# A change to a kernel

A Trainium2 kernel in raw Bass. Each change is traced through the code before it is run; then its result is given, and at the end why.

## The inputs

From the reference program:

~~~python
kernel_name = 'mk_gnn_ffn_d2_gnn_r8_2f459b'
~~~

The reference program's inputs, by name, type and shape:

~~~text
x: float32 [6250, 256]
src: int32 [200000]
dst: int32 [200000]
L0_gnn_W: float32 [256, 256]
L0_gnn_attn_l: float32 [4, 64]
L0_gnn_attn_r: float32 [4, 64]
L0_gnn_bias: float32 [256]
L0_ffn_gate_w: float32 [256, 8]
L0_ffn_gate_b: float32 [8]
L0_ffn_w1: float32 [8, 256, 1024]
L0_ffn_b1: float32 [8, 1024]
L0_ffn_w2: float32 [8, 1024, 256]
L0_ffn_b2: float32 [8, 256]
L1_gnn_W0: float32 [256, 256]
L1_gnn_b0: float32 [256]
L1_gnn_g0: float32 [256]
L1_gnn_bt0: float32 [256]
L1_gnn_W1: float32 [256, 256]
L1_gnn_b1: float32 [256]
L1_gnn_g1: float32 [256]
L1_gnn_bt1: float32 [256]
L1_ffn_Wr: float32 [256, 8]
L1_ffn_br: float32 [8]
L1_ffn_ln_g: float32 [8, 256]
L1_ffn_ln_b: float32 [8, 256]
L1_ffn_W1: float32 [8, 256, 1024]
L1_ffn_b1: float32 [8, 1024]
L1_ffn_W2: float32 [8, 1024, 256]
L1_ffn_b2: float32 [8, 256]
~~~

## The kernel

This version passes the check below. Parts that the changes do not touch are left out, as marked.

~~~python
import math
from contextlib import ExitStack
import numpy as np
import concourse.bass as bass
from concourse import mybir
F32 = mybir.dt.float32
I32 = mybir.dt.int32
BF16 = mybir.dt.bfloat16
F16 = mybir.dt.float16
ALU = mybir.AluOpType
ACT = mybir.ActivationFunctionType
AX_X = mybir.AxisListType.X
RMAX = bass.bass_isa.ReduceOp.max
P = 128
D = 256
KC = D // P
N = 6250
NT = math.ceil(N / P)
LAST = N - (NT - 1) * P
TB = 7
NG = NT // TB
# ... lines 22 to 29 left out
UN = 8
# ... lines 31 to 39 left out
AW = 264
# ... lines 41 to 44 left out
FC = FF // P
# ... lines 46 to 56 left out
VT = math.ceil((N + (E - 1) // VB) / P)
# ... lines 58 to 79 left out
def wait(eng, sem, value):
    if isinstance(value, int) and value <= 0:
        return
    eng.wait_ge(sem, value)
# ... lines 84 to 87 left out
class Chain:
    def __init__(self, eng, sem):
        self.eng, self.sem, self.n = eng, sem, 0
    def __call__(self, ins):
        self.n += 1
        ins.then_inc(self.sem, 1)
        self.eng.wait_ge(self.sem, self.n)
def build(nc, x, src, dst, g0_w, g0_al, g0_ar, g0_bias, f0_gw, f0_gb, f0_w1, f0_b1, f0_w2, f0_b2,
# ... lines 96 to 103 left out
    x_kept = nc.dram_tensor("x_kept", [NT * P, D], F32).ap()
# ... lines 105 to 107 left out
    def rows(a, lo, hi):
        return a[lo * P:hi * P, :].rearrange("(t p) d -> p t d", p=P)
    with ExitStack() as ctx:
# ... lines 111 to 114 left out
        def sem(name):
            taken.append(nc.alloc_semaphore(name=name))
            return taken[-1]
        def reuse_semaphores():
            nc.clear_and_free_semaphores(taken)
            taken.clear()
            nc.all_engine_barrier()
        psum_all = ctx.enter_context(nc.psum_tensor("banks", [P, 8 * 512], F32))
        psum = [psum_all[:, i * 512:(i + 1) * 512] for i in range(8)]
        xres = sb("xres", [P, NT, D])
        xflat = xres[:, :, :].rearrange("p t d -> p (t d)")
# ... lines 126 to 131 left out
        acc = acc_flat.rearrange("p (t d) -> p t d", t=NT)
# ... lines 133 to 140 left out
        bias_bc = room(D)
# ... lines 142 to 160 left out
        parts_flat = parts.rearrange("p t k d -> p (t k d)")
# ... lines 162 to 166 left out
        x_back = arena[:, 0:NT * D].rearrange("p (t d) -> p t d", t=NT)
        ident = sb("ident", [P, P])
        ones = sb("ones", [P, P])
        tri = sb("tri", [P, P])
        iota_n = sb("iota_n", [P, P])
        rings = sb("rings", [P, TB * (D + AW)])
        y_ring = rings[:, 0:TB * D].rearrange("p (t d) -> p t d", t=TB)
        yt_ring = sb("yt_ring", [P, 3, D])
        stage_flat = rings[:, TB * D:]
        stage = stage_flat.rearrange("p (t d) -> p t d", t=TB)
        onehot_t = stage_flat[:, 0:RB * P].bitcast(BF16).rearrange("p (u j n) -> p u j n", u=RB, j=2)
        hmid = rings[:, 0:2 * FF].rearrange("p (s c n) -> p s c n", s=2, c=FC)
        x_in = rings[:, 2 * FF:2 * FF + 2 * D].rearrange("p (s d) -> p s d", s=2)
        y_out = rings[:, 2 * FF + 2 * D:2 * FF + 4 * D].rearrange("p (s d) -> p s d", s=2)
        b1_sb = sb("b1_sb", [P, NE, FC])
        lg_sb = sb("lg_sb", [P, KC, NE])
# ... lines 183 to 188 stand in the diff
        dis = sb("dis", [P, NT])
        small = sb("small", [P, 64])
        eps = sb("eps", [P, 1])
        tile_one = sb("tile_one", [P, 1])
        valid = sb("valid", [P, NT])
        gate_w = sb("gate_w", [P, KC, NE])
        gate_b = sb("gate_b", [P, NE])
# ... lines 196 to 204 left out
        ident16 = sb("ident16", [P, P], BF16)
# ... lines 206 to 212 left out
        def own(a, v):
            return a[:, bass.ds(v, 1)]
        k_c, k_x, k_pad = sem("k_c"), sem("k_x"), sem("k_pad")
        with nc.Block() as block:
            @block.gpsimd
            def _(pool):
                link = Chain(pool, k_c)
# ... lines 220 to 224 left out
                link(pool.memset(ones[:, :], 1.0))
                link(pool.affine_select(out=tri[:, :], in_=ones[:, :], compare_op=ALU.is_ge, fill=0.0,
# ... lines 227 to 231 left out
                link(pool.memset(eps[:, :], LN_EPS))
                link(pool.affine_select(out=tile_one[:, :], in_=ones[:, 0:1], compare_op=ALU.is_ge, fill=0.0,
                                        base=-1, pattern=[[0, 1]], channel_multiplier=1))
                link(pool.memset(valid[:, :], 1.0))
                link(pool.affine_select(out=valid[:, NT - 1:NT], in_=ones[:, 0:1], compare_op=ALU.is_ge, fill=0.0,
                                        base=LAST - 1, pattern=[[0, 1]], channel_multiplier=-1))
                link(pool.memset(xres[:, NT - 1, :], 0.0))
# ... lines 239 to 256 left out
        q_in, q_c, q_pe, q_g, q_t, q_o, q_v, q_z, q_zero = (sem(n) for n in
            ("q_in", "q_c", "q_pe", "q_g", "q_t", "q_o", "q_v", "q_z", "q_zero"))
        HB = NBP // 2
        def count_plan():
# ... lines 261 to 313 left out
            in_, c_, v_, pe_, g_ = (sem("count_" + n) for n in ("in", "c", "v", "pe", "g"))
# ... lines 315 to 322 left out
            def count_dve(dve):
# ... lines 324 to 372 left out
                    for g in range(WG):
                        lo = (g * P + UW - 1) // UW
                        n = height(g) // UW
                        first = 1 if g == 0 else 0
# ... lines 377 to 421 left out
            def fetch_pairs(pool):
                    for k in range(BK):
                        for a, table in ((src_i, src_pad), (dst_i, dst_pad)):
                            pool.indirect_dma_start(out=by_pair(a)[:, k, :], out_offset=None,
                                                    in_=table.rearrange("(b e) -> b e", e=CH),
                                                    in_offset=bass.IndirectOffsetOnAxis(ap=cidx[:, k:k + 1], axis=0)
                                                    ).then_inc(g_, 16)
                    pool.wait_ge(g_, 32 * BK)
            def attend():
                v_, pe_, t_ = (sem("cook_" + n) for n in ("v", "pe", "t"))
# ... lines 432 to 464 left out
                hot, done, copied, zeroed = (sem("fill_" + n) for n in ("hot", "done", "copied", "zeroed"))
                clear = sem("clear")
# ... lines 467 to 534 left out
                s_oh, s_t, s_ht, s_b, s_z, s_w, s_m, s_a, s_acc, s_c, s_one = (
                    sem(tag + "_" + n) for n in ("oh", "t", "ht", "b", "z", "w", "m", "a", "acc", "c", "one"))
# ... lines 537 to 605 left out
                def walk_dve(dve):
# ... lines 607 to 649 left out
                        def body(i):
                            tile = tiles_of(dve, i, mybir.EngineType.DVE, tpack)
                            for u in range(UN):
                                two = (u + 2 < UN or not final(i)) and (i + (u + 2) // UN, (u + 2) % UN)
# ... lines 654 to 711 left out
                    def _(dve):
                        cook_dve(dve)
                        fill_dve(dve)
                        walk_dve(dve)
                    @block.gpsimd
                    def _(pool):
                        fetch_edges(pool)
                    @block.sync
                    def _(sp):
                        keep_sp(sp)
                        walk_sp(sp)
                    @block.tensor
                    def _(pe):
                        cook_pe(pe)
                        fill_pe(pe)
                        walk_pe(pe)
                    @block.scalar
                    def _(act):
                        fill_act(act)
                        walk_act(act)
# ... lines 732 to 756 left out
        with nc.Block() as block:
            @block.sync
            def _(sp):
# ... lines 760 to 762 left out
                for t in range(0, NT - 1, 8):
                    sp.dma_start(xres[:, t:t + 8, :], rows(x, t, t + 8)).then_inc(k_x, 16)
                sp.dma_start(xres[0:LAST, NT - 1, :], x[(NT - 1) * P:N, :]).then_inc(k_x, 16)
                sp.wait_ge(q_z, 1)
                for t in range(0, TILES1, TB):
                    n = min(TB, TILES1 - t)
                    sp.dma_start(rows(expert_in, t, t + n), zeros[:, 0:n, :]).then_inc(q_zero, 16)
# ... lines 770 to 793 left out
            def _(dve):
# ... lines 795 to 832 left out
                for k in range(PCH):
                    dve.tensor_copy(cooked[:, 0, k, :], raw[:, 0, k, :]).then_inc(q_v, 1)
                    dve.tensor_scalar(cooked[:, 1, k, :], raw[:, 1, k, :], lowcol[:, k:k + 1], None,
                                      ALU.subtract).then_inc(q_v, 1)
# ... lines 837 to 868 left out
        def row_stats(tag, sync=None):
            s_st, s_v, s_sq = sem(tag + "_st"), sem(tag + "_v"), sem(tag + "_sq")
            t_a, t_b, var = lnt[:, 3, :], lnt[:, 4, :], lnt[:, 5, :]
            with nc.Block() as block:
                if sync:
                    @block.sync
                    def _(sp):
                        sync(sp)
                @block.vector
                def _(dve):
                    with dve.Fori(0, NG) as i:
                        for u in range(TB):
                            t = i * TB + u
                            dve.bn_stats(stats[:, bass.ds(t, 1), :], xflat[:, bass.ds(t * D, D)]).then_inc(s_st, 1)
# ... lines 883 to 892 left out
                    dve.wait_ge(s_sq, 1)
# ... lines 894 to 897 left out
                def _(act):
                    act.wait_ge(s_v, 6)
                    act.activation(t_a, var, ACT.Sqrt, bias=eps[:, 0:1]).then_inc(s_sq, 1)
        def project(tag, width, w_sb, rows_of, evac, load, n_load, before=None, n_before=0, store=None, gather=None):
            s = {n: sem(tag + "_" + n) for n in ("w", "y", "t", "yt", "f", "e", "b", "q", "h")}
            s["out"] = [sem(f"{tag}_out{u}") for u in range(TB)]
            with nc.Block() as block:
                @block.sync
                def _(sp):
                    load(sp, s["w"])
                    if store:
                        rolled(sp, NG, lambda i: [store(sp, s, i, u) for u in range(TB)])
                        for u in range(TB):
                            sp.wait_ge(s["out"][u], 16 * NG)
                if gather:
                    @block.gpsimd
                    def _(pool):
                        gather(pool)
# ... lines 916 to 927 left out
                def _(act):
                    rows = rows_of.get("act")
                    def fill(eng, s, k, u):
                        wait(eng, s["t"], k - TB + 1)
                        rows(eng, s, k, u)
                    def body(i):
                        for u in range(TB):
                            if rows:
                                rows_ahead(act, fill, i, u)
                            if "act" in evac:
                                evac["act"](act, s, i, u)
                    if rows:
                        for u in range(AHEAD):
                            fill(act, s, u, u)
                    groups(act, body)
                @block.vector
                def _(dve):
                    rows = rows_of.get("dve")
                    if before:
                        before(dve, s)
                    def transposed(i, u):
                        k = i * TB + u
                        dve.wait_ge(s["t"], k + 1)
                        wait(dve, s["f"], k - 1)
                        dve.tensor_copy(yt_ring[:, TURN[u], :], psum[TURN[u]][:, 0:D]).then_inc(s["yt"], 1)
                    def body(i):
                        for u in range(TB):
                            if rows:
                                rows_ahead(dve, rows, i, u)
                            transposed(i, u)
                            if "dve" in evac:
                                if u:
                                    evac["dve"](dve, s, i, u - 1)
                                elif not (isinstance(i, int) and i == 0):
                                    evac["dve"](dve, s, i - 1, TB - 1)
                    if rows:
                        for u in range(AHEAD):
                            rows(dve, s, u, u)
                    groups(dve, body)
                    if "dve" in evac:
                        evac["dve"](dve, s, NG - 1, TB - 1)
                @block.tensor
                def _(pe):
                    pe.wait_ge(s["w"], n_load)
                    wait(pe, s["b"], n_before)
                    def turn(i, u):
                        k = i * TB + u
                        pe.wait_ge(s["y"], k + 1)
                        wait(pe, s["yt"], k - 1)
                        for c in range(KC):
                            last = pe.transpose(psum[TURN[u]][:, c * P:(c + 1) * P],
                                                cols(y_ring[:, u, :], c), ident[:, :])
                        last.then_inc(s["t"], 1)
                    def product(i, u):
                        k = i * TB + u
                        pe.wait_ge(s["yt"], k + 1)
                        wait(pe, s["e"], k - 1)
# ... lines 985 to 988 left out
                    def body(i):
                        for u in range(TB):
                            turn(i, u)
                            if u:
                                product(i, u - 1)
                            elif not (isinstance(i, int) and i == 0):
                                product(i - 1, TB - 1)
                    groups(pe, body)
                    product(NG - 1, TB - 1)
# ... lines 998 to 1006 stand in the diff
            half = VT // 2
            def steps(eng, body):
                body(0)
                body(1)
                with eng.Fori(2, half) as i:
                    body(i)
            with nc.Block() as block:
# ... lines 1014 to 1019 stand in the diff
                            wait(sp, o_pe, t - 1)
                            sp.dma_start(a_ring[:, u, :, :].rearrange("p a n -> p (a n)"),
                                         counts[bass.ds(t * P, P), :]).then_inc(s_a[u], 16)
                    steps(sp, body)
                @block.tensor
                def _(pe):
                    def rows_of(r, u):
                        pe.wait_ge(o_v, r + 2)
                        pe.wait_ge(o_c, r + 1)
# ... lines 1029 to 1039 stand in the diff
                        wait(pe, o_v, t - 1)
                        for a in range(NT):
                            for k in range(3):
                                last = pe.matmul(psum[u][:, 0:D], a_ring[:, u, a, :], parts[:, a, k, :],
# ... lines 1044 to 1049 stand in the diff
                            tile(i, u)
                    steps(pe, body)
                    rows_of(VT - 2, 0)
                @block.scalar
                def _(act):
                    def body(i):
                        for u in range(2):
                            t = 2 * i + u
# ... lines 1058 to 1063 stand in the diff
                    flat = real_of[:, :, :].rearrange("p k t -> p (k t)")
                    def choose(r, u):
                        wait(dve, o_r, r - 1)
# ... lines 1067 to 1090 stand in the diff
                "p (j h n) -> p j h n", j=2, h=HEADS)
            hot, low = onehot[:, 0, :, :], onehot[:, 1, :, :]
            found = small[:, 0:2 * HEADS].rearrange("p (j h) -> p j h", j=2)
            ops = 3 + 2 * HEADS + 4
            def is_wide(eng):
                return eng.value_load(wide[0:1, 0:1], min_val=0, max_val=1) > 0
            with nc.Block() as block:
                @block.sync
                def _(sp):
                    with sp.If(is_wide(sp)):
                        sp.dma_start(src_sb, src_cols).then_inc(f_in, 16)
                        sp.dma_start(dst_sb, dst_cols).then_inc(f_in, 16)
                @block.gpsimd
                def _(pool):
                    with pool.If(is_wide(pool)):
                        with pool.Fori(0, PAIRS) as n:
                            pool.wait_ge(f_v, ops * n + 2)
                            pool.sem_inc(f_go, 1)
                            for j in range(2):
                                pool.indirect_dma_start(out=got[:, 0, j, 0:AW], out_offset=None, in_=table0,
                                                        in_offset=bass.IndirectOffsetOnAxis(
                                                            ap=idx_ring[:, j:j + 1], axis=0)).then_inc(f_g, 16)
                @block.vector
                def _(dve):
                    def pair(n, own_, t):
                        at = [1]
                        def link(ins):
                            ins.then_inc(f_v, 1)
                            at[0] += 1
                            dve.wait_ge(f_v, ops * n + at[0])
                        link(dve.tensor_copy(idx_ring[:, 0:2], src_sb[:, bass.ds(2 * own_, 2)]))
                        link(dve.tensor_tensor(hot, iota_n[:, :].unsqueeze(1).broadcast_to([P, 2, P]),
                                               dst_sb[:, bass.ds(2 * own_, 2)].unsqueeze(2).broadcast_to([P, 2, P]),
# ... lines 1124 to 1140 left out
                    with dve.If(is_wide(dve)):
# ... lines 1142 to 1144 left out
                        with dve.Fori(0, STEPS) as i:
# ... lines 1146 to 1152 left out
                def _(pe):
                    with pe.If(is_wide(pe)):
                        with pe.Fori(0, PAIRS) as n:
                            pe.wait_ge(f_v, ops * n + 4 + 2 * HEADS)
                            for j in range(2):
                                for h in range(HEADS):
                                    last = pe.transpose(cols(psum[j], h), masked[:, j, h, :], ident[:, :])
                            last.then_inc(f_t, 1)
        row_stats("ln0", lambda sp: (sp.wait_ge(q_zero, 16 * math.ceil(TILES1 / TB)), sp.wait_ge(q_o, 32)))
        def load_gat(sp, s):
            sp.dma_start(wraw, g0_w.rearrange("(c k) n -> k c n", c=KC)).then_inc(s, 16)
            for a, v in enumerate((g0_al, g0_ar)):
                sp.dma_start(attn[:, a, :], v.rearrange("h d -> (h d)").partition_broadcast(P)).then_inc(s, 16)
# ... lines 1166 to 1174 left out
        def gat_out_act(act, s, i, u):
            k = i * TB + u
            act.wait_ge(s["f"], k + 1)
            wait(act, s["out"][u], 16 * i)
            act.copy(er_flat[:, bass.ds(k * 8, HEADS)], psum[3 + TURN[u]][:, GW:AW])
            act.copy(stage[:, u, 0:GW], psum[3 + TURN[u]][:, 0:GW]).then_inc(s["e"], 1)
        def gat_out_dve(dve, s, i, u):
            k = i * TB + u
            xs = xflat[:, bass.ds(k * D, D)]
            dve.tensor_tensor(xs, xs, y_ring[:, u, :], ALU.add).then_inc(s["h"], 1)
            dve.wait_ge(s["e"], k + 1)
            dve.tensor_copy(el_flat[:, bass.ds(k * HEADS, HEADS)], stage[:, u, D:GW]).then_inc(s["b"], 1)
            dve.tensor_scalar(stage[:, u, GW:AW], stage[:, u, D:GW], 0.2, None, ALU.mult).then_inc(s["q"], 1)
        def gat_store(sp, s, i, u):
            k = i * TB + u
            sp.wait_ge(s["q"], k + 1)
            sp.dma_start(table0[bass.ds(k * P, P), :], stage[:, u, :]).then_inc(s["out"][u], 16)
        el_flat = el_all.rearrange("p t n -> p (t n)")
        er_flat = er_u.rearrange("p t n -> p (t n)")
        def gat_rows(act, s, t, u):
            wait(act, s["h"], t - TB + 1)
# ... lines 1196 to 1199 left out
        m_v, m_p = sem("m_v"), sem("m_p")
        with nc.Block() as block:
            @block.gpsimd
            def _(pool):
                pool.wait_ge(m_v, 3)
                pool.partition_all_reduce(small[:, 8:16], small[:, 0:8], P, RMAX).then_inc(m_p, 1)
                pool.wait_ge(m_p, 1)
            @block.vector
            def _(dve):
                link = Chain(dve, m_v)
                by_head = el_all.rearrange("p t n -> p n t")
                link(dve.tensor_reduce(small[:, 0:4], by_head, AX_X, ALU.max))
                link(dve.tensor_reduce(small[:, 4:8], by_head, AX_X, ALU.min))
                link(dve.tensor_scalar(small[:, 4:8], small[:, 4:8], -1.0, None, ALU.mult))
                dve.wait_ge(m_p, 1)
                link(dve.tensor_tensor(small[:, 16:20], small[:, 8:12], small[:, 12:16], ALU.add))
                link(dve.tensor_reduce(small[:, 20:21], small[:, 16:20], AX_X, ALU.max))
                link(dve.tensor_scalar(wide[:, :], small[0:1, 20:21], SPAN, None, ALU.is_gt))
                link(dve.tensor_copy(peak, small[:, 8:12].unsqueeze(1).broadcast_to([P, NT, HEADS])))
        own_peaks()
        b_v = sem("b_v")
        with nc.Block() as block:
            @block.vector
            def _(dve):
                link = Chain(dve, b_v)
                er, low = er_u[:, :, 0:4], er_u[:, :, 4:8]
                link(dve.tensor_tensor(el_all, er, peak, ALU.add))
                link(dve.scalar_tensor_tensor(out=peak, in0=el_all, scalar=0.2, in1=el_all,
                                              op0=ALU.mult, op1=ALU.max))
                link(dve.scalar_tensor_tensor(out=low, in0=er, scalar=0.2, in1=peak, op0=ALU.mult, op1=ALU.subtract))
                link(dve.tensor_tensor(er, er, peak, ALU.subtract))
                for k in range(3):
                    link(dve.tensor_copy(er_parts[:, :, k, :], er_u[:, :, :]))
                    if k < 2:
                        link(dve.tensor_tensor(er_u[:, :, :], er_u[:, :, :], er_parts[:, :, k, :], ALU.subtract))
# ... lines 1235 to 1237 left out
        a_v, a_s, a_in = sem("a_v"), sem("a_s"), sem("a_in")
        halves = [stage[:, :, 0:D], y_ring]
        biased, added = [], []
        with nc.Block() as block:
            @block.sync
            def _(sp):
                sp.dma_start(bias_bc, g0_bias.partition_broadcast(P)).then_inc(a_in, 16)
                sp.dma_start(gate_w[:, :, :], f0_gw.rearrange("(c k) n -> k c n", c=KC)).then_inc(a_in, 16)
                sp.dma_start(gate_b[:, :], f0_gb.partition_broadcast(P)).then_inc(a_in, 16)
                sp.wait_ge(a_in, 48)
            @block.vector
            def _(dve):
                link = Chain(dve, a_v)
                den = acc[:, :, D:GW]
                def add_exp(g):
                    xs = xres[:, g * TB:(g + 1) * TB, :]
# ... lines 1254 to 1262 left out
                dve.wait_ge(a_in, 48)
                for g in range(NG):
                    t0, t1 = g * TB, (g + 1) * TB
                    a, xs = acc[:, t0:t1, 0:D], xres[:, t0:t1, :]
# ... lines 1267 to 1276 left out
            def _(act):
                act.wait_ge(a_v, 3)
                act.activation(lnt[:, 4, :], lnt[:, 3, :], ACT.Sqrt).then_inc(a_s, 1)
                for g in range(NG):
                    act.wait_ge(a_v, max(biased[g], added[g - 2] if g >= 2 else 0))
                    act.activation(halves[g % 2], acc[:, g * TB:(g + 1) * TB, 0:D], ACT.Relu, scale=-1.0).then_inc(a_s, 1)
                    act.wait_ge(a_s, 2 * g + 2)
                    act.activation(halves[g % 2], halves[g % 2], ACT.Exp, scale=-1.0).then_inc(a_s, 1)
        def load_gate(w, b):
            def load(sp, s):
                sp.dma_start(gate_w[:, :, :], w.rearrange("(c k) n -> k c n", c=KC)).then_inc(s, 16)
                sp.dma_start(gate_b[:, :], b.partition_broadcast(P)).then_inc(s, 16)
# ... lines 1289 to 1294 left out
        def route(tag, choices, cap):
            s_v, s_a, s_p = sem(tag + "_v"), sem(tag + "_a"), sem(tag + "_p")
# ... lines 1297 to 1314 left out
            with nc.Block() as block:
                @block.scalar
                def _(act):
                    act.wait_ge(s_v, 2)
                    act.activation(probs, probs, ACT.Exp).then_inc(s_a, 1)
                @block.tensor
                def _(pe):
                    pe.wait_ge(s_p, 1)
                    flat = chosen.rearrange("p t e -> p (t e)")
                    pe.matmul(psum[0][:, 0:W], tri[:, :], flat, start=True, stop=True)
                    pe.matmul(psum[1][:, 0:W], ones[:, :], flat, start=True, stop=True).then_inc(s_p, 1)
# ... lines 1326 to 1387 left out
        def dispatch(tag, choices, tiles, w2):
            s_w2 = sem(tag + "_w2")
            s_go = sem(tag + "_go")
            s_out = [sem(f"{tag}_s{u}") for u in range(TB)]
            with nc.Block() as block:
                @block.sync
                def _(sp):
                    for e in range(NE):
                        sp.dma_start(w2_sb[:, e, :, :], w2[e].rearrange("(c k) d -> k c d", c=FC)).then_inc(s_w2, 16)
                    sp.wait_ge(s_w2, 16 * NE)
                @block.scalar
                def _(act):
                    with act.Fori(0, NT) as t:
                        act.activation(arena[:, bass.ds(t * D + y_at, D)], xflat[:, bass.ds(t * D, D)], ACT.Identity,
                                       bias=own(nmr, t), scale=own(rstd, t)).then_inc(s_go, 1)
                @block.gpsimd
                def _(pool):
                    for t in range(NT):
                        pool.wait_ge(s_go, t + 1)
                        wait(pool, s_out[t % TB], 16 * choices * (t // TB))
                        for k in range(choices):
                            pool.indirect_dma_start(
                                out=expert_in, out_offset=bass.IndirectOffsetOnAxis(
                                    ap=slot[:, 2 * k, t:t + 1], axis=0),
                                in_=y_all[:, t * D:(t + 1) * D], in_offset=None,
                                bounds_check=tiles * P - 1, oob_is_err=False).then_inc(s_out[t % TB], 16)
                    for u in range(TB):
                        pool.wait_ge(s_out[u], 16 * choices * NG)
        def experts(tag, tiles, w1, b1, b2, func, affine):
            s_w, s_b, s_bt, s_t, s_x, s_h, s_hm, s_y, s_yo, s_go = (
                sem(tag + "_" + n) for n in ("w", "b", "bt", "t", "x", "h", "hm", "y", "yo", "go"))
            s_in = [sem(f"{tag}_in{u}") for u in range(2)]
            s_w1 = [sem(f"{tag}_w1{u}") for u in range(2)]
            w1_rows = w1.rearrange("e k f -> (e k) f")
            s_out = [sem(f"{tag}_out{u}") for u in range(2)]
            raw = y_out.rearrange("p s d -> p (s d)")
            n_raw = 3 if affine else 1
            half = tiles // 2
# ... lines 1426 to 1430 left out
            def first(k):
# ... lines 1432 to 1434 left out
            with nc.Block() as block:
                @block.sync
                def _(sp):
# ... lines 1438 to 1442 left out
                    sp.dma_start(b2_bc, b2.rearrange("e d -> (e d)").partition_broadcast(P)).then_inc(s_w, 16)
                    def load(k, u):
                        wait(sp, s_t, k - 1)
                        sp.dma_start(x_in[:, u, :], expert_in[bass.ds(k * P, P), :]).then_inc(s_in[u], 16)
                    def load_w1(k, u):
                        e = sp.value_load(tile_e[0:1, bass.ds(k, 1)], min_val=0, max_val=NE - 1)
                        wait(sp, s_h, 2 * (k - 1))
# ... lines 1450 to 1463 left out
                def _(pool):
                    def store(k, u):
                        pool.wait_ge(s_yo, k + 1)
                        pool.sem_inc(s_go, 1)
                        pool.dma_start(expert_out[bass.ds(k * P, P), :], y_out[:, u, :]).then_inc(s_out[u], 16)
                    with pool.Fori(0, half) as i:
                        for u in range(2):
                            store(2 * i + u, u)
                    for u in range(2):
                        pool.wait_ge(s_out[u], 16 * half)
                @block.vector
                def _(dve):
# ... lines 1476 to 1483 left out
                    def rows_in(k, u):
                        dve.wait_ge(s_t, k + 1)
                        wait(dve, s_h, 2 * (k - 1))
# ... lines 1487 to 1496 left out
                        last.then_inc(s_x, 1)
                    def rows_out(k, u):
                        dve.wait_ge(s_y, k + 1)
                        wait(dve, s_out[u], 8 * (k - u))
# ... lines 1501 to 1514 left out
                def _(act):
                    act.wait_ge(s_bt, 2)
                    def body(i):
                        for u in range(2):
                            k = 2 * i + u
                            e = act.value_load(tile_e[0:1, bass.ds(k, 1)], min_val=0, max_val=NE - 1)
                            wait(act, s_y, k - 1)
                            for h in range(2):
                                act.wait_ge(s_h, 2 * k + h + 1)
                                for c in range(h * FC // 2, (h + 1) * FC // 2):
                                    last = act.activation(
                                        hmid[:, u, c, :], psum[2 * u + h][:, (c % 4) * P:(c % 4 + 1) * P], func,
                                        bias=b1_sb[:, :, :].rearrange("p e c -> p (e c)")[:, bass.ds(e * FC + c, 1)])
# ... lines 1528 to 1530 left out
                def _(pe):
# ... lines 1532 to 1539 left out
                    def turn(k, u):
                        pe.wait_ge(s_in[u], 8 * (k - u) + 16)
                        wait(pe, s_x, k - 1)
# ... lines 1543 to 1545 left out
                    def layer1(k, u):
                        pe.wait_ge(s_x, k + 1)
                        pe.wait_ge(s_w1[u], 8 * (k - u) + 16)
                        for h in range(2):
                            wait(pe, s_hm, 2 * (k - 2) + h + 1)
# ... lines 1551 to 1557 left out
                    def layer2(k, u, e):
                        pe.wait_ge(s_hm, 2 * k + 2)
                        wait(pe, s_yo, k - 1)
# ... lines 1561 to 1579 left out
        def combine(tag, choices, tiles, write_out):
            s_v, s_done, s_out, s_k = (sem(tag + "_" + n) for n in ("v", "done", "out", "k"))
            s_g = [sem(f"{tag}_g{u}") for u in range(TB)]
            picks = [pick_a, pick_b][:choices]
            with nc.Block() as block:
                @block.scalar
                def _(act):
                    if choices == 1:
                        for t in range(NT):
                            act.wait_ge(s_g[t % TB], 16 * (t // TB + 1))
                            act.activation(pick_a[:, t, :], pick_a[:, t, :], ACT.Copy,
                                           scale=wgt[:, 0, t:t + 1]).then_inc(s_k, 1)
                @block.gpsimd
                def _(pool):
                    for t in range(NT):
                        wait(pool, s_g[t % TB], 16 * choices * (t // TB))
                        for k in range(choices):
                            pool.indirect_dma_start(
                                out=picks[k][:, t, :], out_offset=None, in_=expert_out[0:tiles * P, :],
                                in_offset=bass.IndirectOffsetOnAxis(ap=slot[:, 2 * k + 1, t:t + 1], axis=0)
                                ).then_inc(s_g[t % TB], 16)
                @block.vector
                def _(dve):
                    if choices == 1:
# ... lines 1604 to 1606 left out
                        link = Chain(dve, s_v)
                        link(dve.memset(zero, 0.0))
                        for g in range(NG):
# ... lines 1610 to 1612 left out
                            link(dve.copy_predicated(y, mask, zero.broadcast_to([P, TB * D])))
# ... lines 1614 to 1616 left out
                            xs = xflat[:, g * TB * D:(g + 1) * TB * D]
                            link(dve.tensor_tensor(xs, xs, y, ALU.add))
                    else:
                        def body(i):
                            for u in range(TB):
                                t = i * TB + u
                                a, b = (arena[:, bass.ds(t * D + k * NT * D, D)] for k in range(2))
                                xs = xflat[:, bass.ds(t * D, D)]
                                dve.wait_ge(s_g[u], 32 * (i + 1))
                                dve.tensor_scalar(a, a, own(wgt[:, 0, :], t), None, ALU.mult).then_inc(s_v, 1)
                                dve.wait_ge(s_v, 2 * t + 1)
                                dve.scalar_tensor_tensor(out=b, in0=b, scalar=own(wgt[:, 1, :], t), in1=a,
                                                         op0=ALU.mult, op1=ALU.add).then_inc(s_v, 1)
                                dve.wait_ge(s_v, 2 * t + 2)
                                dve.tensor_tensor(xs, xs, b, ALU.add).then_inc(s_done, 1)
                        rolled(dve, NG, body)
                @block.sync
                def _(sp):
                    if write_out:
                        for g in range(NG):
                            sp.wait_ge(s_done, (g + 1) * TB)
                            hi = min((g + 1) * TB, NT - 1)
                            sp.dma_start(rows(out, g * TB, hi), xres[:, g * TB:hi, :]).then_inc(s_out, 16)
                        sp.dma_start(out[(NT - 1) * P:N, :], xres[0:LAST, NT - 1, :]).then_inc(s_out, 16)
                        sp.wait_ge(s_out, 16 * (NG + 1))
# ... lines 1642 to 1645 left out
        def part(k, n):
            return parts_flat[:, bass.ds(k * 3 * D + n * D, D)]
        def gcn_out(act, s, i, u):
            k = i * TB + u
            act.wait_ge(s["f"], k + 1)
            wait(act, s["q"], k - TB + 1)
            act.activation(part(k, 0), psum[3 + TURN[u]][:, 0:D], ACT.Copy, scale=own(dis[:, :], k))
            act.activation(stage[:, u, 0:D], psum[3 + TURN[u]][:, 0:D], ACT.Copy,
                           scale=own(dis[:, :], k)).then_inc(s["e"], 1)
        def gcn_parts(dve, s, i, u):
            k = i * TB + u
            rest = stage[:, u, 0:D]
            dve.wait_ge(s["e"], k + 1)
            dve.tensor_tensor(rest, rest, part(k, 0), ALU.subtract).then_inc(s["h"], 1)
            dve.wait_ge(s["h"], 2 * k + 1)
            dve.tensor_copy(part(k, 1), rest).then_inc(s["h"], 1)
            dve.wait_ge(s["h"], 2 * k + 2)
            dve.tensor_tensor(part(k, 2), rest, part(k, 1), ALU.subtract).then_inc(s["q"], 1)
        def batchnorm_rows(dve, s, t, u):
            wait(dve, s["t"], t - TB + 1)
# ... lines 1666 to 1736 stand in the diff
        dispatch("send0", 1, TILES0, f0_w2)
        experts("ffn0", TILES0, f0_w1, f0_b1, f0_b2, ACT.Relu, None)
        combine("back0", 1, TILES0, False)
        reuse_semaphores()
        row_stats("ln2")
        keep = sem("keep")
        with nc.Block() as block:
            @block.sync
            def _(sp):
                for g in range(NG):
# ... lines 1747 to 1757 stand in the diff
        route("route1", 2, 1 << 20)
        dispatch("send1", 2, TILES1, f1_w2)
        experts("ffn1", TILES1, f1_w1, f1_b1, f1_b2, ACT.Gelu, (f1_lg, f1_lb))
        combine("back1", 2, TILES1, True)
_INS = ["x", "src", "dst", "L0_gnn_W", "L0_gnn_attn_l", "L0_gnn_attn_r", "L0_gnn_bias", "L0_ffn_gate_w",
        "L0_ffn_gate_b", "L0_ffn_w1", "L0_ffn_b1", "L0_ffn_w2", "L0_ffn_b2", "L1_gnn_W0", "L1_gnn_b0",
        "L1_gnn_g0", "L1_gnn_bt0", "L1_gnn_W1", "L1_gnn_b1", "L1_gnn_g1", "L1_gnn_bt1", "L1_ffn_Wr",
        "L1_ffn_br", "L1_ffn_ln_g", "L1_ffn_ln_b", "L1_ffn_W1", "L1_ffn_b1", "L1_ffn_W2", "L1_ffn_b2"]
def kernel(**inputs):
# ... lines 1767 to 1774 left out
    args.append(nc.dram_tensor("out_x", (N, D), F32, kind="ExternalOutput").ap())
    build(nc, *args)
    return run_bass_kernel_spmd(nc, [arrays], core_ids=[0]).results[0]["out_x"]
~~~

## The check

Each version is built for the chip and then run in the instruction-level simulator with its race detector on. The run must end, and the outputs must be finite and agree with the reference within bounds. A version can fail by a data race, a semaphore race, a deadlock, NaN or inf, wrong values, a read of memory that it has not written, or a refusal by the build. The simulator fills memory that was never written with NaN and refuses most reads of bytes that still belong to an earlier tile.

## Change 1, to the kernel above

~~~diff
--- before.py
+++ after.py
@@ -183,6 +183,9 @@
         lb_sb = sb("lb_sb", [P, KC, NE])
         bn_g = room(D)
         bn_b = room(D)
+        centre, total, squares = (rings[:, n * D:(n + 1) * D] for n in range(3))
+        own_row = rings[:, 3 * D:5 * D].rearrange("p (u d) -> p u d", u=2)
+        square = rings[:, 5 * D:7 * D].rearrange("p (u d) -> p u d", u=2)
         stats = sb("stats", [P, NT, 6])
         lnt = sb("lnt", [P, 6, NT])
         mean, rstd, nmr = lnt[:, 0, :], lnt[:, 1, :], lnt[:, 2, :]
@@ -998,9 +1001,10 @@
         def layernorm_rows(act, s, t, u):
             act.activation(y_ring[:, u, :], xflat[:, bass.ds(t * D, D)], ACT.Identity,
                            bias=own(nmr, t), scale=own(rstd, t)).then_inc(s["y"], 1)
-        def dense_walk(tag, bias):
-            a_in, o_pe, o_v, o_r, o_c, o_z, o_acc = (
-                sem(tag + "_" + n) for n in ("bias", "pe", "v", "r", "c", "z", "acc"))
+        def dense_walk(tag, bias, g, bt):
+            a_in, o_pe, o_v, o_r, o_c, o_acc, o_k, o_d, o_s, o_sq, o_first, o_mean, o_clear = (
+                sem(tag + "_" + n) for n in ("bias", "pe", "v", "r", "c", "acc", "k", "d", "s", "sq", "first",
+                                             "mean", "clear"))
             s_a = [sem(f"{tag}_a{u}") for u in range(2)]
             seen = yt_ring[:, 0:2, :]
             pick = stage_flat[:, 0:4 * P].rearrange("p (u k n) -> p u k n", u=2, k=2)
@@ -1014,6 +1018,8 @@
                 @block.sync
                 def _(sp):
                     sp.dma_start(bias_bc, bias.partition_broadcast(P)).then_inc(a_in, 16)
+                    sp.dma_start(bn_g, g.partition_broadcast(P)).then_inc(a_in, 16)
+                    sp.dma_start(bn_b, bt.partition_broadcast(P)).then_inc(a_in, 16)
                     def body(i):
                         for u in range(2):
                             t = 2 * i + u
@@ -1029,11 +1035,7 @@
                         wait(pe, o_acc, r - 1)
                         into = psum[2 + u][:, 0:D]
                         pe.matmul(into, pick[:, u, 0, :], seen[:, u, :], start=True, stop=False)
-                        pe.matmul(into, pick[:, u, 1, :], seen[:, 1 - u, :], start=False, stop=False)
-                        for k in range(3):
-                            last = pe.matmul(into, ident16[:, :], parts_flat[:, bass.ds(r * 3 * D + k * D, D)],
-                                             start=False, stop=(k == 2))
-                        last.then_inc(o_r, 1)
+                        pe.matmul(into, pick[:, u, 1, :], seen[:, 1 - u, :], start=False, stop=True).then_inc(o_r, 1)
                     def tile(i, u):
                         t = 2 * i + u
                         pe.wait_ge(s_a[u], 16 * i + 16)
@@ -1044,6 +1046,9 @@
                                                  start=(a == 0 and k == 0), stop=(a == NT - 1 and k == 2))
                             if a == 7 and not (isinstance(i, int) and i == 0):
                                 rows_of(t - 2, u)
+                            if a == 23 and isinstance(t, int) and t == 2:
+                                pe.wait_ge(o_first, 1)
+                                pe.matmul(psum[4][:, 0:D], ones[:, :], xres[:, 0, :], start=True, stop=True).then_inc(o_mean, 1)
                         last.then_inc(o_pe, 1)
                     def body(i):
                         for u in range(2):
@@ -1058,6 +1063,11 @@
                             act.wait_ge(o_pe, t + 1)
                             wait(act, o_r, t - 1)
                             act.copy(seen[:, u, :], psum[u][:, 0:D]).then_inc(o_v, 1)
+                            if not (isinstance(t, int) and t == 0):
+                                act.wait_ge(o_d, t)
+                                wait(act, o_s, t - 2)
+                                act.activation(square[:, 1 - u, :], xflat[:, bass.ds((t - 1) * D, D)],
+                                               ACT.Square).then_inc(o_sq, 1)
                     steps(act, body)
                 @block.vector
                 def _(dve):
@@ -1067,24 +1077,51 @@
                         dve.tensor_scalar(pick[:, u, 0, :], iota_n[:, :], flat[:, bass.ds(r, 1)], None, ALU.is_equal)
                         dve.tensor_scalar(pick[:, u, 1, :], iota_n[:, :], flat[:, bass.ds(r + VT + 1, 1)], None,
                                           ALU.is_equal).then_inc(o_c, 1)
-                    def finish(r, u):
-                        z = xflat[:, bass.ds(r * D, D)]
+                    def squared(r, u, n):
+                        dve.wait_ge(o_sq, r + 1)
+                        dve.tensor_tensor(squares[0:n, :], squares[0:n, :], square[0:n, u, :], ALU.add).then_inc(o_s, 1)
+                    def finish(r, u, n=P):
+                        z, mine = xflat[:, bass.ds(r * D, D)], own_row[:, u, :]
+                        first = isinstance(r, int) and r == 0
+                        dve.tensor_tensor(mine, part(r, 0), part(r, 1), ALU.add).then_inc(o_k, 1)
+                        dve.wait_ge(o_k, 3 * r + 1)
+                        dve.tensor_tensor(mine, mine, part(r, 2), ALU.add).then_inc(o_k, 1)
+                        dve.wait_ge(o_k, 3 * r + 2)
                         dve.wait_ge(o_r, r + 1)
-                        dve.scalar_tensor_tensor(out=z, in0=psum[2 + u][:, 0:D], scalar=own(dis[:, :], r), in1=bias_bc,
-                                                 op0=ALU.mult, op1=ALU.add).then_inc(o_acc, 1)
+                        dve.tensor_tensor(mine, mine, psum[2 + u][:, 0:D], ALU.add).then_inc(o_acc, 1)
                         dve.wait_ge(o_acc, r + 1)
-                        dve.tensor_scalar(z, z, 0.0, None, ALU.max).then_inc(o_z, 1)
-                    dve.wait_ge(a_in, 16)
+                        dve.scalar_tensor_tensor(out=z, in0=mine, scalar=own(dis[:, :], r), in1=bias_bc,
+                                                 op0=ALU.mult, op1=ALU.add).then_inc(o_k, 1)
+                        dve.wait_ge(o_k, 3 * r + 3)
+                        if first:
+                            dve.tensor_scalar(z, z, 0.0, None, ALU.max).then_inc(o_first, 1)
+                            dve.wait_ge(o_mean, 1)
+                            dve.tensor_scalar(centre, psum[4][:, 0:D], 1.0 / P, None, ALU.mult).then_inc(o_first, 1)
+                            dve.wait_ge(o_first, 2)
+                        dve.scalar_tensor_tensor(out=z, in0=z, scalar=0.0, in1=centre,
+                                                 op0=ALU.max, op1=ALU.subtract).then_inc(o_d, 1)
+                        dve.wait_ge(o_d, r + 1)
+                        dve.tensor_tensor(total[0:n, :], total[0:n, :], z[0:n, :], ALU.add)
+                        if not first:
+                            squared(r - 1, 1 - u, P)
+                    dve.memset(total, 0.0).then_inc(o_clear, 1)
+                    dve.memset(squares, 0.0).then_inc(o_clear, 1)
+                    dve.wait_ge(o_clear, 2)
+                    dve.wait_ge(a_in, 48)
                     choose(0, 0)
                     choose(1, 1)
-                    with dve.Fori(0, half - 2) as i:
+                    def two(i):
                         for u in range(2):
                             finish(2 * i + u, u)
                             choose(2 * i + u + 2, u)
+                    two(0)
+                    with dve.Fori(1, half - 2) as i:
+                        two(i)
                     finish(NT - 3, 0)
                     choose(NT - 1, 0)
                     finish(NT - 2, 1)
-                    finish(NT - 1, 0)
+                    finish(NT - 1, 0, LAST)
+                    squared(NT - 1, 0, LAST)
         def own_peaks():
             f_in, f_v, f_go, f_g, f_t = (sem("peak_" + n) for n in ("in", "v", "go", "g", "t"))
             masked = msg.rearrange("p u j n -> p (u j n)")[:, 0:2 * HEADS * P].rearrange(
@@ -1666,71 +1703,47 @@
             dve.tensor_tensor(y_ring[:, u, :], xflat[:, bass.ds(t * D, D)], bn_g, ALU.mult).then_inc(s["b"], 1)
             dve.wait_ge(s["b"], t + 1)
             dve.tensor_tensor(y_ring[:, u, :], y_ring[:, u, :], bn_b, ALU.add).then_inc(s["y"], 1)
-        def batch_stats(tag, g, bt, add_to_x):
-            s_in, s_m, s_v, s_sq, s_c, s_x, s_back = (
-                sem(tag + "_" + n) for n in ("in", "m", "v", "sq", "c", "x", "back"))
-            mu = stage[:, 0, 0:D]
-            def group(i):
-                return xflat[:, bass.ds(i * TB * D, TB * D)].rearrange("p (t d) -> p t d", t=TB)
-            def column_sums(pe, bank, source, ready):
-                for g_ in range(NG):
-                    if ready:
-                        pe.wait_ge(ready, g_ + 1)
-                    for u in range(TB):
-                        t = g_ * TB + u
-                        r = LAST if t == NT - 1 else P
-                        last = pe.matmul(psum[bank][:, 0:D], ones[0:r, :], source(t, u)[0:r, :],
-                                         start=(t == 0), stop=(t == NT - 1))
-                    last.then_inc(s_m, 1)
+        def batch_stats(tag, add_to_x):
+            s_m, s_v, s_sq = (sem(tag + "_" + n) for n in ("m", "v", "sq"))
+            s_back = [sem(f"{tag}_back{g_}") for g_ in range(NG)]
+            mu, var = stage[:, 0, 0:D], stage[:, 1, 0:D]
             with nc.Block() as block:
-                @block.sync
-                def _(sp):
-                    sp.dma_start(bn_g, g.partition_broadcast(P)).then_inc(s_in, 16)
-                    sp.dma_start(bn_b, bt.partition_broadcast(P)).then_inc(s_in, 16)
-                    if add_to_x:
+                if add_to_x:
+                    @block.sync
+                    def _(sp):
                         for g_ in range(NG):
                             sp.dma_start(x_back[:, g_ * TB:(g_ + 1) * TB, :],
-                                         rows(x_kept, g_ * TB, (g_ + 1) * TB)).then_inc(s_back, 16)
+                                         rows(x_kept, g_ * TB, (g_ + 1) * TB)).then_inc(s_back[g_], 16)
                 @block.vector
                 def _(dve):
-                    dve.wait_ge(s_in, 32)
+                    link = Chain(dve, s_v)
+                    dve.wait_ge(s_m, 1)
+                    link(dve.tensor_scalar(mu, psum[0][:, 0:D], 1.0 / N, None, ALU.mult))
+                    link(dve.tensor_tensor(var, mu, mu, ALU.mult))
+                    link(dve.scalar_tensor_tensor(out=var, in0=psum[1][:, 0:D], scalar=1.0 / N, in1=var,
+                                                  op0=ALU.mult, op1=ALU.subtract))
+                    link(dve.tensor_scalar(var, var, 0.0, None, ALU.max))
+                    dve.wait_ge(s_sq, 1)
+                    link(dve.reciprocal(var, var))
+                    link(dve.tensor_tensor(bn_g, bn_g, var, ALU.mult))
+                    link(dve.tensor_tensor(mu, mu, bn_g, ALU.mult))
+                    link(dve.tensor_tensor(bn_b, bn_b, mu, ALU.subtract))
                     if add_to_x:
-                        for g_ in range(NG):
-                            xs = x_back[:, g_ * TB:(g_ + 1) * TB, :]
-                            dve.wait_ge(s_back, 16 * NG)
-                            dve.tensor_tensor(xs, xs, bn_b.unsqueeze(1).broadcast_to([P, TB, D]),
-                                              ALU.add).then_inc(s_x, 1)
-                    dve.wait_ge(s_m, NG)
-                    link = Chain(dve, s_v)
-                    link(dve.tensor_scalar(mu, psum[0][:, 0:D], 1.0 / N, None, ALU.mult))
-                    with dve.Fori(0, NG) as i:
-                        a = group(i)
-                        dve.tensor_tensor(a, a, mu.unsqueeze(1).broadcast_to([P, TB, D]), ALU.subtract).then_inc(s_c, 1)
-                    dve.wait_ge(s_m, 2 * NG)
-                    link(dve.tensor_scalar(mu, psum[1][:, 0:D], 1.0 / N, None, ALU.mult))
-                    dve.wait_ge(s_sq, NG + 1)
-                    link(dve.reciprocal(mu, mu))
-                    link(dve.tensor_tensor(bn_g, bn_g, mu, ALU.mult))
-                    if add_to_x:
-                        dve.wait_ge(s_x, NG)
                         for g_ in range(NG):
                             a = xres[:, g_ * TB:(g_ + 1) * TB, :]
                             xs = x_back[:, g_ * TB:(g_ + 1) * TB, :]
                             link(dve.tensor_tensor(a, a, bn_g.unsqueeze(1).broadcast_to([P, TB, D]), ALU.mult))
+                            link(dve.tensor_tensor(a, a, bn_b.unsqueeze(1).broadcast_to([P, TB, D]), ALU.add))
+                            dve.wait_ge(s_back[g_], 16)
                             link(dve.tensor_tensor(a, a, xs, ALU.add))
                 @block.scalar
                 def _(act):
-                    for g_ in range(NG):
-                        act.wait_ge(s_c, g_ + 1)
-                        if g_:
-                            act.wait_ge(s_m, NG + g_)
-                        act.activation(y_ring, xres[:, g_ * TB:(g_ + 1) * TB, :], ACT.Square).then_inc(s_sq, 1)
-                    act.wait_ge(s_v, 2)
-                    act.activation(mu, mu, ACT.Sqrt, bias=eps[:, 0:1]).then_inc(s_sq, 1)
+                    act.wait_ge(s_v, 4)
+                    act.activation(var, var, ACT.Sqrt, bias=eps[:, 0:1]).then_inc(s_sq, 1)
                 @block.tensor
                 def _(pe):
-                    column_sums(pe, 0, lambda t, u: xres[:, t, :], None)
-                    column_sums(pe, 1, lambda t, u: y_ring[:, u, :], s_sq)
+                    pe.matmul(psum[0][:, 0:D], ones[:, :], total, start=True, stop=True)
+                    pe.matmul(psum[1][:, 0:D], ones[:, :], squares, start=True, stop=True).then_inc(s_m, 1)
         row_stats("ln1")
         project("gate0", NE, gate_w, {"act": layernorm_rows}, {"dve": take_logits}, load_gate(f0_gw, f0_gb), 32)
         route("route0", 1, CAP)
@@ -1747,11 +1760,11 @@
                     sp.dma_start(rows(x_kept, g * TB, (g + 1) * TB), xres[:, g * TB:(g + 1) * TB, :]).then_inc(keep, 16)
                 sp.wait_ge(keep, 16 * NG)
         project("gcn0", D, wgcn, {"act": layernorm_rows}, {"act": gcn_out, "dve": gcn_parts}, load_w(g1_w0), 16)
-        dense_walk("gcn0_walk", g1_b0)
-        batch_stats("bn0", g1_g0, g1_bt0, False)
+        dense_walk("gcn0_walk", g1_b0, g1_g0, g1_bt0)
+        batch_stats("bn0", False)
         project("gcn1", D, wgcn, {"dve": batchnorm_rows}, {"act": gcn_out, "dve": gcn_parts}, load_w(g1_w1), 16)
-        dense_walk("gcn1_walk", g1_b1)
-        batch_stats("bn1", g1_g1, g1_bt1, True)
+        dense_walk("gcn1_walk", g1_b1, g1_g1, g1_bt1)
+        batch_stats("bn1", True)
         reuse_semaphores()
         row_stats("ln3")
         project("gate1", NE, gate_w, {"act": layernorm_rows}, {"dve": take_logits}, load_gate(f1_wr, f1_br), 32)
~~~

### Trace

1. Hunks in order.
 - Set-up: new views `centre, total, squares` at rings columns 0:3D, `own_row` 3D:5D, `square` 5D:7D.
 - `dense_walk` head: takes `g, bt`; drops `o_z`; adds o_k, o_d, o_s, o_sq, o_first, o_mean, o_clear.
 - Sync: loads `bn_g`, `bn_b` on `a_in`, now 48.
 - PE: `rows_of` loses the three `ident16` matmuls; a matmul into psum[4] is added at t=2, a=23.
 - ACT: a Square of tile t-1 into `square[:, 1 - u, :]`.
 - DVE: `finish` rewritten, `squared` added, memsets, first trip peeled.
 - `batch_stats`: two matmuls over `total` and `squares`, affine folded into bn_g/bn_b, `s_back` per group.
 - Call sites pass the new arguments.

2. Space of the new views. D=256, TB=7, so `y_ring` is columns 0:7D and `stage_flat` starts at 7D. The views end at 7D. `pick` is in stage_flat and `seen` is in `yt_ring`, so neither meets them. `mu` and `var` are stage slots 0 and 1, from 7D on, so they do not cover `total` or `squares`. `y_ring` itself is idle in the walk, whose work sits in its own Block. Where `a_ring` and `room` put their bytes is left out, so an overlap of bn_g with them is not decided here.

3. Tile counts. N=6250 gives NT=49 and LAST=106. `rows_of(VT - 2, 0)` must be the last row tile, r=48, so VT=50 and half=25. DVE runs `two(0)`: finish 0, choose 2, finish 1, choose 3. Then Fori(1, 23) does finish 2..45 and choose up to 47. The tail does finish 46, choose 48, finish 47, finish 48. No tile is lost or repeated.

4. Can the peeled mean deadlock? `steps` calls body(0) and body(1) with Python integers, so t==2 is met once. PE at t=2 issues `rows_of(0, 0)` at a=7, needing o_v 2 and o_c 1. ACT copies 0 and 1: body 0 has no Square, and body 1 copies before it waits on `o_d` 1. So o_r reaches 1, DVE reaches `o_first` 1, PE at a=23 runs the mean and o_mean becomes 1. DVE then makes `centre` and waits o_first 2. The matmul's read of `xres[:, 0, :]` lies between o_first 1 and o_mean 1, and DVE rewrites z later. psum[4] is a bank separate from 0 to 3, so the open group in psum[0] keeps its bits. This place holds.

5. ACT against DVE in a middle trip, t=10. ACT copies seen 10 (o_v=11), then waits o_d 10, which is finish(9). That needs o_r 10 from PE tile 11 at a=7, which needs o_v 11: already there. PE tile 11 starts on `wait(pe, o_v, t - 1)`=10: met. `wait(act, o_s, t - 2)`=8 means squared(7), issued in finish(8). There is no cycle. The Square writes slot 1-u=1 for tile 9, and `squared(9, 1)` reads slot 1. Last: t=49 writes tile 48 to slot 0 after o_d 49, which follows rows_of(48) with o_v 50. The walk ends.

6. `finish` by hand for r=0: o_k 1, 2, then o_acc 1, then o_k 3, each waited before the next read of `mine` or z. For r=5 the values are 16, 17, o_acc 6, 18. The psum bank is freed by o_acc, as `wait(pe, o_acc, r - 1)` expects. One PSUM operand per instruction, fp32 output in SBUF: legal.

7. The accumulators. `total` is written in finish(r) with no increment and next read in finish(r+1). Between them the DVE waits on o_k 3(r+1)+1, whose increment comes from a later instruction of the same FIFO. `choose` likewise puts o_c only on the second of two instructions, so the wait covers the earlier total add. `total` is ordered.

8. `squares` in a middle trip: squared(r-1) ends finish(r); finish(r+1) passes several waits on later DVE increments before squared(r). These order it too.

9. `squares` at the tail. finish(48, 0, LAST) ends with
 `squared(r - 1, 1 - u, P)`, that is squared(47): wait o_sq 48, then `squares += square[1]`, inc o_s to 48. The very next DVE line is `squared(NT - 1, 0, LAST)`: wait o_sq 49, then `squares[0:106] += square[0]`. Does o_sq 49 stand behind squared(47)? ACT at t=49 waits o_d 49, which is incremented by the z subtraction before the total add and before squared(47), and o_s 47, which is squared(46). Neither covers o_s 48. No DVE wait on o_s exists anywhere.

10. So the second add reads `squares` rows 0:106 that the preceding DVE instruction has just written, with no wait tied to that write. The Trainium skill's Vector-engine page says the drain between DVE instructions does not make a same-engine read-after-write safe and that a semaphore is needed; here there is also no intervening DVE instruction. The printed code otherwise waits between dependent DVE steps, as in `Chain`, `gcn_parts` and `finish` itself. This access pair is unordered on every schedule, in both walks.

11. `batch_stats`. With z'=z-centre, mean total/N and variance squares/N-mean², bn_b minus mean times the scaled bn_g is the right shift, and `batchnorm_rows` applies z*bn_g+bn_b. The Sqrt waits s_v 4 and DVE waits s_sq 1 before reciprocal. Padding rows are cut from both sums by n=106. `s_back[g_]` has one DMA of 16 each. The arithmetic holds.

12. Semaphores: about 86 are taken between the two reuse calls, under the 256 on the core, of which some are reserved. o_sq, o_s and o_d each have one incrementing engine, so no count is filled by another source.

13. Weighing: the one fault found is the read-after-write on `squares` between squared(47) and squared(48), present on every run of `gcn0_walk`. Values would probably come out right in simulation, but a race detector that tracks same-engine dependencies should report it. The left-out placement of `a_ring` and `room` remains a smaller doubt. The forecast is a data race.

Verdict before the run: it fails with a data race (chance of passing: 13 in 100).

### Result

The version failed with a data race.

~~~text
RaceCondition: Single-core race (core 0)
READ(rings) without proper synchronization with prior op WRITE(rings) which is DVE instruction #8040, but this READ is only synchronized with DVE instructions through #8038.
Prior Instruction I-45242 : DVE TensorTensor wait:S[gcn0_walk_sq]>=48 out=[dt.float32@rings_set+512:[[3640, 128], [1, 256]]] in=[dt.float32@rings_set+512:[[3640, 128], [1, 256]], dt.float32@rings_set+1536:[[3640, 128], [1, 256]]] op=AluOpType.add  update:S[gcn0_walk_s]++1
Current Instruction I-45244 : DVE TensorTensor wait:S[gcn0_walk_sq]>=49 out=[dt.float32@rings_set+512:[[3640, 106], [1, 256]]] in=[dt.float32@rings_set+512:[[3640, 106], [1, 256]], dt.float32@rings_set+1280:[[3640, 106], [1, 256]]] op=AluOpType.add  update:S[gcn0_walk_s]++1
~~~

## Trying a fix

Steps 9 and 10 found this fault. DVE #8040, I-45242 with `gcn0_walk_sq` 48, is squared(47); I-45244, with 49, is squared(48), synchronized only through #8038. Both use `squares` at element 512. The second add must wait for `o_s` 48.

~~~diff
--- before.py
+++ after.py
@@ -1122,4 +1122,5 @@
                     finish(NT - 2, 1)
                     finish(NT - 1, 0, LAST)
+                    dve.wait_ge(o_s, NT - 1)
                     squared(NT - 1, 0, LAST)
         def own_peaks():
~~~

squared(0) to squared(47) raise `o_s` to exactly 48, so the new wait is met by the add that wrote `squares` and cannot deadlock. Both walks share the line. Earlier `squares` adds are separated by `o_k` waits. The remaining risk is a hidden fault later on: the left-out placement of `bn_g` and `bn_b`, now loaded during the walk, or the changed arithmetic of `batch_stats`. Passing is likely. Chance of passing: 87 in 100.

The patched version passed the check.

The patched version passed, though it was not run on a chip. The wait cures the fault: it asks for the count that the preceding add raises, once per walk, and it keeps every part of the change. The printed code shows no second place to mend. The pass also answers, within the check, the forecast's doubt over `bn_g` and `bn_b`, which rested on left-out lines.

## Why change 1 failed

The deciding rule is the Trainium skill's, on VectorE: the drain does not make a same-engine read-after-write safe. In earlier trips the waits of the next `finish` on later DVE increments stood between two `squared` calls; between the last two calls, in the unrolled tail, there is no such wait. That page measured stale reads in other forms, so whether a chip would return stale data here is not shown.

The trace in hindsight. The forecast was right, and by the right cause; steps 9 and 10 decided it. One detail of step 4 is false: body(0) holds both t=0 and t=1, so it does have a Square, at t=1; it is t=0 that has none. The wait on `o_d` 1 is there too, not in body(1), whose waits on `o_d` are for 2 and 3. Its conclusion stands, since the t=1 copy still comes before the wait on o_d 1.

The pass of the patched version supports steps 7 and 8, since the earlier updates of `total` and `squares` needed no added wait. It bears out the conclusions of steps 4 and 5 in both walks, which end without a hang, and step 11's arithmetic, within the check's bounds. Step 3's VT=50 is inferred, since the values behind `VT` are left out, and the reported counts 48 and 49 come from `NT`, so they do not test it. The end of the patched run does support it in part: DVE waits for 49 Squares, which ACT issues only if VT is at least 50. The placement that step 2 left open raised no report. The race in the second walk was never reported on its own, because the failing run stopped in the first.

To carry over. When a loop's running sum on VectorE is kept safe by the waits of the next trip, check the unrolled tail, where two updates can become neighbours: the second needs an explicit drain or a wait that covers the first, on its own increment or on that of a later VectorE compute instruction. When its other operand comes from another engine, a wait on the producer does not give that unless the producer's engine had itself first made a wait that covers the first update.
